# A change to a kernel

A Trainium2 kernel in raw Bass. Each change is traced through the code before it is run; then its result is given, and at the end why.

## The inputs

From the reference program:

~~~python
kernel_name = 'mk_xattn_ffn_d2_seqx_r8_77def8'
~~~

The reference program's inputs, by name, type and shape:

~~~text
x: float32 [4, 512, 128]
ctx_1024: float32 [4, 32, 128]
mask_BxS2_bk0: bool [4, 32]
L0_xattn_qkv_w: float32 [384, 128]
L0_xattn_qkv_b: float32 [384]
L0_xattn_sa_out_w: float32 [128, 128]
L0_xattn_sa_out_b: float32 [128]
L0_xattn_in_proj_w: float32 [384, 128]
L0_xattn_in_proj_b: float32 [384]
L0_xattn_mha_out_w: float32 [128, 128]
L0_xattn_mha_out_b: float32 [128]
L0_xattn_lin1_w: float32 [512, 128]
L0_xattn_lin1_b: float32 [512]
L0_xattn_lin2_w: float32 [128, 512]
L0_xattn_lin2_b: float32 [128]
L0_xattn_ln1_g: float32 [128]
L0_xattn_ln1_b: float32 [128]
L0_xattn_ln2_g: float32 [128]
L0_xattn_ln2_b: float32 [128]
L0_xattn_ln3_g: float32 [128]
L0_xattn_ln3_b: float32 [128]
L0_ffn_gate_w: float32 [128, 8]
L0_ffn_gate_b: float32 [8]
L0_ffn_w1: float32 [8, 128, 128]
L0_ffn_b1: float32 [8, 128]
L0_ffn_w2: float32 [8, 128, 128]
L0_ffn_b2: float32 [8, 128]
L1_xattn_ln_x_w: float32 [128]
L1_xattn_ln_x_b: float32 [128]
L1_xattn_ln_l_w: float32 [128]
L1_xattn_ln_l_b: float32 [128]
L1_xattn_Wq: float32 [128, 512]
L1_xattn_Wkv: float32 [128, 1024]
L1_xattn_q_scale: float32 [64]
L1_xattn_k_scale: float32 [64]
L1_xattn_Wo: float32 [512, 128]
L1_xattn_ln_o_w: float32 [128]
L1_xattn_ln_o_b: float32 [128]
L1_ffn_gate_weight: float32 [32, 128]
L1_ffn_e_score_correction_bias: float32 [32]
L1_ffn_experts_gate_up: float32 [32, 128, 128]
L1_ffn_experts_down: float32 [32, 128, 64]
L1_ffn_shared_gate_w: float32 [128, 128]
L1_ffn_shared_up_w: float32 [128, 128]
L1_ffn_shared_down_w: float32 [128, 128]
~~~

## The kernel

This version passes the check below. Parts that the changes do not touch are left out, as marked.

~~~python
from contextlib import ExitStack
import concourse.bass as bass
from concourse import mybir
F32, F16, BF16, U8 = mybir.dt.float32, mybir.dt.float16, mybir.dt.bfloat16, mybir.dt.uint8
ALU = mybir.AluOpType
ACT = mybir.ActivationFunctionType
AX = mybir.AxisListType
P = 128
B, S, M = 4, 512, 32
NT = S // P
H0, D0 = 8, 16
FF = 512
FC = FF // P
E0, K0 = 8, 2
H1, D1 = 8, 64
INNER = H1 * D1
PAIRS = H1 // 2
HG = P // M
E1, I1 = 32, 64
EP = E1 // 2
PLANES = EP + 1
NG, TG, K1 = 8, 4, 6
GS = E1 // NG
ROUTE_SCALE = 2.5
SIM_SCALE = 8.0
EPS = 1e-5
L2_EPS = 1e-12
SENT = -3.0e38
PICK = 3.0e38
MASKED = 1.0e30
EXP_ROOM = 80.0
WS = 2.0 ** 10
AS = 2.0 ** 6
DS = 1.0 / (WS * AS)
QS = 2.0 ** 8
LNS = (6, 2)
PARTS = 3
SLAB_A = [("ident", P), ("head_of_row", H0),
# ... lines 39 to 42 left out
SLAB_B = [("lin2T", FC * P), ("gate_w", E0), ("w2", E0 * P), ("Wo", PAIRS * P),
          ("route_wT", E1), ("downT", EP * P), ("sh_downT", P)]
SLAB_S = [("lin1T", FF), ("w1", E0 * P), ("Wk", INNER), ("Wv", INNER), ("Wq", INNER)]
SLAB_G = [("gateT", EP * P), ("upT", EP * P)]
SLAB_H = [("sh_gateT", P), ("sh_upT", P)]
ROWS = [("ln3_g", P), ("ln3_b", P), ("lno_w", P), ("lno_b", P), ("gate_b", E0), ("route_b", E1),
        ("qs_row", D1), ("ks_row", D1)]
LAYER0 = (["x_stats", "x_norm", "x_turn", "fold", "fold_back", "n1_norm", "n1_turn", "q0", "scores", "exp0",
           "probs", "probs_turn", "ca", "ca_back", "n2_norm", "n2_turn"] + [("lin1", k) for k in range(FC)] +
          ["lin2", "lin2_back", "n3_norm", "y_stats", "y_norm", "y_turn", "gate0", "comb0_turn"] +
          [("expert", e) for e in range(E0)] + ["moe_out", "moe_back", "lat_norm", "lat_turn"])
ATTN = []
for _g in range(H1 // HG):
    ATTN.append(("ctx", _g, 0))
    ATTN += [("own", _h, _kt) for _h in range(_g * HG, (_g + 1) * HG) for _kt in range(NT)]
NS = len(ATTN)
LAG = 2
TILES = [[("qk_rows", 0)], [], [("v_rows", 0), ("l2norm", 0)]]
for _k in range(1, NT):
    TILES += [[("halves", _k - 1), ("qk_rows", _k)], [("turn_A", _k - 1)],
              [("turn_B", _k - 1), ("v_rows", _k), ("l2norm", _k)]]
TILES += [[("halves", NT - 1)], [("turn_A", NT - 1)], [("turn_B", NT - 1)]]
PAIR_AT = [14, 23, 32, NS + LAG - 1]
LAYER1 = ([("attn", n) for n in range(NS + LAG + 2)] +
          ["wo", "wo_back", "no_norm", "z_stats", "z_norm", "z_turn", "route", "route_pick", "comb1_turn"] +
          [("ffn", p) for p in range(PLANES)] + ["ffn_out", "ffn_back"])
EARLY = [0, 0, 3, 4, 5, 5, 8, 9, 10, 11, 12, 15, 16, 18, 18, 21, 22, 23, 24, 25, 26, 27, 27, 28, 29, 32, 33, 36]
LATE = [("attn", NS + LAG), ("attn", NS + LAG + 1), "wo", "wo_back", "no_norm", "z_stats", "z_turn", "route",
        "route_pick", "route_pick", ("ffn", 0), ("ffn", 2)]
PROLOGUE = [("set_up", 0)]
for _step in LAYER0:
    PROLOGUE.append(_step)
    if _step in ("fold", "q0", "ca_back", "lin2"):
        PROLOGUE.append(("set_up", 1 + ("fold", "q0", "ca_back", "lin2").index(_step)))
def merged():
    at = {}
    def put(after, stream, steps):
        at.setdefault(after, []).extend((stream, s) for s in steps)
    experts = LAYER0.index(("expert", 0))
    for at_attn, step in zip(EARLY, LAYER0[:experts], strict=True):
        put(("attn", at_attn), 0, [step])
    for after, step in zip(LATE, LAYER0[experts:], strict=True):
        put(after, 0, [step])
    for p, steps in zip(range(3, PLANES), TILES[:-1], strict=True):
        put(("ffn", p), 2, steps)
    put("ffn_back", 2, TILES[-1])
    return [s for x in LAYER1 for s in [(1, x)] + at.get(x, [])]
BODY = merged()
def width(cols):
    return sum(n for _, n in cols)
def offsets(cols):
    at, out = 0, {}
    for name, n in cols:
        out[name] = (at, n)
        at += n
    return out
def two_layer_kernel(nc, x, ctx_in, mask, slab_a, slab_b, slab_s, slab_g, slab_h, rows, b2_in, sel0_in, sel1_in,
                     out):
    with ExitStack() as stack:
        def sb(name, shape, dt=F32):
            return stack.enter_context(nc.sbuf_tensor("s_" + name, shape, dt))
        def sem(name):
            return stack.enter_context(nc.semaphore(name))
        def sem2(name):
            return [sem(f"{name}_layer{hf}") for hf in range(2)]
        X0 = sb("X0", [P, NT * P])
        X = sb("X", [P, 2, NT * P])
        Y = sb("Y", [P, NT * P])
# ... lines 111 to 153 left out
        WA, WB = sb("WA", [P, width(SLAB_A)]), sb("WB", [P, width(SLAB_B)])
        RW = sb("RW", [P, width(ROWS)])
        WH = sb("WH", [P, width(SLAB_H)])
        halves = sb("halves", [P, 2, width(SLAB_S) + width(SLAB_G) + width(SLAB_H)], F16)
        WSP = vt[:, :, :, :].rearrange("p t a d -> p (t a d)")[:, 0:width(SLAB_S)]
        WG = big[:, :, :, :].rearrange("p k h s -> p (k h s)").bitcast(F32)[:, 0:width(SLAB_G)]
# ... lines 160 to 164 left out
        def W(name, k=None, n=P):
            return where[name] if k is None else where[name][:, k * n:(k + 1) * n]
        def W16(name, part, k=0, n=P):
            at = split_at[name][0] + k * n
            return halves[:, part, at:at + n]
        PIECES = [("lin1T", 0, FF), ("w1", 0, E0 * P), ("Wk", 0, INNER), ("Wv", 0, INNER), ("Wq", 0, INNER)]
# ... lines 171 to 176 left out
        b2 = sb("b2", [PARTS * E0, P])
        b2r = sb("b2r", [PARTS * E0, P])
        b2p = sb("b2p", [PARTS * E0, PARTS, P], BF16)
# ... lines 180 to 200 left out
        sqc, vctx, kcn = fr[:, 0, :], fr[:, 1, :], fr[:, 2, :]
        PS = stack.enter_context(nc.psum_tensor("PS", [P, 8, 512], F32))
        TR, MM, SA, SB_ = 0, 1, 2, 3
        def bank(hf, which):
            return PS[:, 4 * hf + which, :]
        ctx_loaded, wa_in, ws_in, wb_in, wg_in, small_in = (sem(n) for n in (
            "ctx_loaded", "wa_in", "ws_in", "wb_in", "wg_in", "small_in"))
        x_loaded, x0_free, y_ready, stored = (sem(n) for n in ("x_loaded", "x0_free", "y_ready", "stored"))
        su_pe, su_act, su_dve, su_pool = (sem(n) for n in ("su_pe", "su_act", "su_dve", "su_pool"))
        high_done, low_done = sem("high_done"), sem("low_done")
        dve_step, pool_step = sem("dve_step"), sem("pool_step")
        staged0, staged1 = sem("staged0"), sem("staged1")
        stats_ready, rstd_ready, nrm_ready, nrmT_psum, feat_ready, split_ready = (sem2(n) for n in (
            "stats_ready", "rstd_ready", "nrm_ready", "nrmT_psum", "feat_ready", "split_ready"))
        prod_psum, res_ready, resT_psum = (sem2(n) for n in ("prod_psum", "res_ready", "resT_psum"))
        q0_psum, q0_ready, score_psum, centred, exped, rec_ready, probs_ready, probT_psum, pT0_ready, pT1_ready = (
            sem(n) for n in ("q0_psum", "q0_ready", "score_psum", "centred", "exped", "rec_ready", "probs_ready",
                             "probT_psum", "pT0_ready", "pT1_ready"))
        lin1_psum, hid_ready = sem("lin1_psum"), sem("hid_ready")
        gate_psum, comb_ready, combT_psum, combT_ready = (sem2(n) for n in (
            "gate_psum", "comb_ready", "combT_psum", "combT_ready"))
        h_psum, w0_psum, relu_ready, gated, down_done, moe_ready = (sem(n) for n in (
            "h_psum", "w0_psum", "relu_ready", "gated", "down_done", "moe_ready"))
        x_moved = sem("x_moved")
        qk_psum, v_psum, sq_ready, ssq_ready, rn_ready, qk_used, low_ready = (sem(n) for n in (
            "qk_psum", "v_psum", "sq_ready", "ssq_ready", "rn_ready", "qk_used", "low_ready"))
        high_qk = sem("high_qk")
        v_ready, qT_psum, kA_psum, kB_psum, qT_ready, kA_ready, kB_ready = (sem(n) for n in (
            "v_ready", "qT_psum", "kA_psum", "kB_psum", "qT_ready", "kA_ready", "kB_ready"))
        sim_psum, exp_done, pv_done, head_psum, head_out, pair_ready = (sem(n) for n in (
            "sim_psum", "exp_done", "pv_done", "head_psum", "head_out", "pair_ready"))
        wo_ready, sig_ready = sem("wo_ready"), sem("sig_ready")
        g_psum, u_psum, w1_psum, silu_ready, u_gated, act_ready, ffn_down, ffn_ready = (sem(n) for n in (
            "g_psum", "u_psum", "w1_psum", "silu_ready", "u_gated", "act_ready", "ffn_down", "ffn_ready"))
        block = stack.enter_context(nc.Block())
        @block.sync
        def _(sp):
            def batch(dram, b):
                return dram[bass.ds(b, 1)].rearrange("o (p t) f -> p (o t f)", p=P)
# ... lines 240 to 242 left out
            sp.dma_start(WSP, slab_s).then_inc(ws_in, 16)
            sp.dma_start(RW[:, :], rows[0, :].partition_broadcast(P)).then_inc(small_in, 16)
            sp.dma_start(maskb[:, :], mask).then_inc(small_in, 16)
            sp.dma_start(b2[:, :], b2_in).then_inc(small_in, 16)
            sp.dma_start(sel0[:, :], sel0_in).then_inc(small_in, 16)
            sp.dma_start(sel1[:, :], sel1_in).then_inc(small_in, 16)
            sp.dma_start(WB[:, :], slab_b).then_inc(wb_in, 16)
            sp.dma_start(WG, slab_g).then_inc(wg_in, 16)
# ... lines 251 to 264 left out
        def _(pe):
            mm = nc.tensor.matmul
            def turn(dst, src):
                for t in range(NT):
                    last = nc.tensor.transpose(dst[:, t * P:(t + 1) * P], src[:, t * P:(t + 1) * P], ident)
                return last
            def mm3(dst, stat_parts, mov_parts, start=True, stop=True):
                mm(dst, stat_parts[0], mov_parts[0], start=start, stop=False)
                mm(dst, stat_parts[0], mov_parts[1], start=False, stop=False)
                return mm(dst, stat_parts[1], mov_parts[0], start=False, stop=stop)
            def set_up(part):
                if part == 0:
                    pe.wait_ge(ctx_loaded, 16)
                    pe.wait_ge(wa_in, 16)
                    nc.tensor.transpose(PS[:, 4, 0:P], ctx_tok, ident).then_inc(su_pe, 1)
                    mm(PS[:, 5, 0:P], W("sa_wv"), W("sa_oT"), start=True, stop=True).then_inc(su_pe, 1)
                    mm(PS[:, 6, 0:1], W("sa_oT"), W("sa_bv"), start=True, stop=True).then_inc(su_pe, 1)
                    pe.wait_ge(su_act, 1)
                    mm(PS[:, 7, 0:P], W("wkT"), memT, start=True, stop=True)
                    mm(PS[:, 7, P:2 * P], W("wvT"), memT, start=True, stop=True).then_inc(su_pe, 1)
                    pe.wait_ge(su_dve, 2)
                    nc.tensor.transpose(PS[:, 4, 0:P], ctx_nrm, ident).then_inc(su_pe, 1)
                elif part == 2:
                    pe.wait_ge(su_dve, 3)
                    pe.wait_ge(su_act, 2)
                    for k in range(2 * B):
                        last = mm(PS[:, 5 + k // 4, k % 4 * P:(k % 4 + 1) * P], Vb_all[:, k * P:(k + 1) * P],
                                  W("mha_oT"), start=True, stop=True)
                    last.then_inc(su_pe, 1)
                elif part == 3:
                    pe.wait_ge(ws_in, 16)
                    pe.wait_ge(su_act, 3)
                    mm(PS[:, 7, :], ctx_nT, W("Wk"), start=True, stop=True).then_inc(su_pe, 1)
                    mm(PS[:, 4, :], ctx_nT, W("Wv"), start=True, stop=True).then_inc(su_pe, 1)
                elif part == 4:
                    pe.wait_ge(small_in, 80)
                    pe.wait_ge(su_dve, 5)
                    pe.wait_ge(su_act, 4)
                    for s in range(2):
                        dst = PS[:, 5 + s, :].bitcast(F16).rearrange("p (h k) -> p h k", k=P)
                        for h in range(H1):
                            last = nc.tensor.transpose(dst[:, h, :], k16[:, h, s * D1:s * D1 + P], id16[:, :])
                    last.then_inc(su_pe, 1)
            def layer0(step, b):
                name, k = step if isinstance(step, tuple) else (step, 0)
                def tokens_to_features(n, turned, dst):
                    pe.wait_ge(nrm_ready[0], b * LNS[0] + n)
                    turn(bank(0, dst), nrm[:, 0, :]).then_inc(nrmT_psum[0], 1)
                def features_to_tokens(n):
                    pe.wait_ge(res_ready[0], b * 3 + n)
                    turn(bank(0, TR), res[:, 0, :]).then_inc(resT_psum[0], 1)
                if name == "x_turn":
                    tokens_to_features(1, 1, MM)
                elif name == "fold":
                    pe.wait_ge(feat_ready[0], b * 5 + 1)
                    pe.wait_ge(su_act, 2)
                    mm(bank(0, SA), foldT[:, :], feat[:, 0, :], start=True, stop=True).then_inc(prod_psum[0], 1)
                elif name == "fold_back":
                    features_to_tokens(1)
                elif name == "n1_turn":
                    tokens_to_features(2, 2, MM)
                elif name == "q0":
# ... lines 327 to 374 left out
                elif name == "comb0_turn":
                    pe.wait_ge(comb_ready[0], b + 1)
                    dst = bank(0, SB_).bitcast(BF16)
                    for t in range(NT):
                        last = nc.tensor.transpose(dst[0:PARTS * E0, t * P:(t + 1) * P],
                                                   part0[:, t, :, :].rearrange("p k e -> p (k e)"), idb[:, :])
                    last.then_inc(combT_psum[0], 1)
                elif name in ("expert", "moe_out"):
                    e = k if name == "expert" else E0
                    if e < E0:
                        if e == 0:
                            pe.wait_ge(split_ready[0], b * 3 + 2)
                            pe.wait_ge(low_done, 2)
                        if e >= 2:
                            pe.wait_ge(relu_ready, b * E0 + e - 1)
                        mm3(bank(0, (TR, MM)[e % 2]), [W16("w1", s, e) for s in range(2)],
                            [xh[:, :], xl[:, :]]).then_inc(h_psum, 1)
                    if e == 0:
                        pe.wait_ge(combT_ready[0], b + 1)
                        pe.wait_ge(su_dve, 7)
                        for s in range(PARTS):
                            mm(bank(0, SB_), b2p[:, s, :], comb0T[:, :], start=(s == 0), stop=False)
                    else:
                        pe.wait_ge(gated, b * E0 + e)
                        mm(bank(0, SB_), W("w2", e - 1), er[:, 2 + (e - 1) % 2, :], start=False, stop=(e == E0))\
                            .then_inc(down_done, 1)
                    if e < E0:
                        mm(bank(0, SA), sel0[:, e * P:(e + 1) * P], comb0T[:, :], start=True, stop=True)\
                            .then_inc(w0_psum, 1)
# ... lines 404 to 408 left out
            def tiles(step, b):
                name, k = step
                n = b * NT + k + 1
                lat = [z[:, k * P:(k + 1) * P] for z in (lath, latl)]
                def turn16(which, src, at):
                    dst = bank(0, which).bitcast(F16).rearrange("p (h k) -> p h k", k=P)
                    for h in range(H1):
                        last = nc.tensor.transpose(dst[:, h, :], src[:, h, at:at + P], id16[:, :])
                    return last
                if name == "qk_rows":
                    if k == 0:
                        pe.wait_ge(split_ready[0], b * 3 + 3)
                        pe.wait_ge(low_done, len(PIECES))
                    else:
                        pe.wait_ge(qk_used, n - 1)
                    mm3(bank(0, MM), lat, [W16("Wq", s, 0, INNER) for s in range(2)])
                    mm3(bank(0, SA), lat, [W16("Wk", s, 0, INNER) for s in range(2)]).then_inc(qk_psum, 1)
                elif name == "v_rows":
                    if k > 0:
                        pe.wait_ge(kA_ready, n - 1)
                    mm3(bank(0, SB_), lat, [W16("Wv", s, 0, INNER) for s in range(2)]).then_inc(v_psum, 1)
                elif name == "turn_A":
                    pe.wait_ge(low_ready, n)
                    if k > 0:
                        pe.wait_ge(kB_ready, n - 1)
                    turn16(TR, q16, 0).then_inc(qT_psum, 1)
                    pe.wait_ge(v_ready, n)
                    turn16(SB_, k16, 0).then_inc(kA_psum, 1)
                elif name == "turn_B":
                    pe.wait_ge(qT_ready, n)
                    turn16(TR, k16, D1).then_inc(kB_psum, 1)
            def layer1(step, b):
                name, k = step if isinstance(step, tuple) else (step, 0)
                def values(n):
                    kind, h, kt = ATTN[n]
                    pe.wait_ge(exp_done, b * NS + n + 1)
                    if kind == "ctx":
                        return
                    if kt == 0 and h >= 2:
                        pe.wait_ge(head_out, b * H1 + h - 1)
                    mm(bank(1, SA + h % 2), vt[:, kt, h // 2, D1 * (h % 2):D1 * (h % 2) + P], pr[:, kt, :],
                       start=(kt == 0), stop=False).then_inc(pv_done, 1)
                    if kt == NT - 1:
                        mm(bank(1, SA + h % 2), vc[:, h, :], pc[:, h // HG, :], start=False, stop=True)\
                            .then_inc(head_psum, 1)
# ... lines 454 to 515 left out
                        mm(bank(1, SB_), W("downT", p - 1) if p <= EP else W("sh_downT"),
                           fr[:, 2 + (p - 1) % 2, :], start=(p == 1), stop=(p == PLANES)).then_inc(ffn_down, 1)
                    if p < EP:
                        mm(bank(1, SA), sel1[:, p * P:(p + 1) * P], comb1T[:, :], start=True, stop=True)\
                            .then_inc(w1_psum, 1)
                elif name == "ffn_back":
                    pe.wait_ge(ffn_ready, b + 1)
                    turn(bank(1, TR), res[:, 1, :]).then_inc(resT_psum[1], 1)
            for step in PROLOGUE:
                set_up(step[1]) if step[0] == "set_up" else layer0(step, 0)
            for step in sum(TILES, []):
                tiles(step, 0)
            with pe.Fori(0, B - 1) as i:
                for stream, step in BODY:
                    (layer0, layer1, tiles)[stream](step, i if stream == 1 else i + 1)
            for step in LAYER1:
                layer1(step, B - 1)
        @block.scalar
        def _(act):
            def copy(dst, src, scale=1.0):
                return nc.scalar.activation(dst, src, ACT.Copy, scale=scale)
            def affine(dst, src, scale, bias):
                return nc.scalar.activation(dst, src, ACT.Identity, bias=bias, scale=scale)
            def set_up(part):
                if part == 0:
                    act.wait_ge(su_pe, 1)
                    copy(memT, PS[:, 4, 0:P]).then_inc(su_act, 1)
                    act.wait_ge(su_pe, 2)
                    copy(foldT[:, :], PS[:, 5, 0:P]).then_inc(su_act, 1)
                    act.wait_ge(su_pe, 5)
                    affine(ctx_nT, PS[:, 4, 0:P], W("lnx_w"), W("lnx_b")).then_inc(su_act, 1)
                elif part == 2:
                    act.wait_ge(su_pe, 6)
                    copy(Vp_all[:, :, :, :].rearrange("p b h c -> p (b h) c"),
                         PS[:, 5:7, :].rearrange("p a (h c) -> p (a h) c", c=P)).then_inc(su_act, 1)
                elif part == 3:
                    act.wait_ge(su_pe, 7)
                    nc.scalar.activation(sqc, PS[:, 7, :], ACT.Square).then_inc(su_act, 1)
                    act.wait_ge(su_pe, 8)
                    copy(vctx, PS[:, 4, :]).then_inc(su_act, 1)
            def split_high(n):
                nm, c0, cols = PIECES[n]
                if nm in dict(SLAB_G) or nm in dict(SLAB_H):
                    act.wait_ge(wg_in, 32)
                else:
                    act.wait_ge(ws_in, 16)
                at = split_at[nm][0] + c0
                copy(halves[:, 0, at:at + cols], W(nm)[:, c0:c0 + cols], WS).then_inc(high_done, 1)
            def layer0(step, b):
                name, k = step if isinstance(step, tuple) else (step, 0)
                def features_out(n, scale=None, bias=None, scaled_at=None, high=None):
                    act.wait_ge(nrmT_psum[0], b * 5 + n)
                    src, dst = bank(0, MM), feat[:, 0, :]
                    last = copy(dst, src) if scale is None else affine(dst, src, scale, bias)
                    if high is not None:
                        last = copy(high, src, AS) if scale is None else \
                            affine(high, src, scaled[:, scaled_at:scaled_at + 1],
                                   scaled[:, scaled_at + 1:scaled_at + 2])
                    last.then_inc(feat_ready[0], 1)
                if name == "x_turn":
                    features_out(1)
                elif name == "n1_turn":
                    features_out(2, W("ln1_g"), W("ln1_b"))
                elif name == "q0":
                    act.wait_ge(q0_psum, b + 1)
                    affine(q0T[:, :], bank(0, SA), 1.0, W("bq")).then_inc(q0_ready, 1)
                elif name == "exp0":
                    act.wait_ge(centred, b + 1)
                    nc.scalar.activation(sc, sc, ACT.Exp, scale=float(D0) ** -0.5).then_inc(exped, 1)
                elif name == "probs_turn":
                    act.wait_ge(probT_psum, b + 1)
                    copy(pT[:, 0, :], bank(0, SA)).then_inc(pT0_ready, 1)
                elif name == "n2_turn":
                    features_out(3, W("ln2_g"), W("ln2_b"), 0, xh[:, :])
                elif name == "lin1":
                    act.wait_ge(lin1_psum, b * FC + k + 1)
                    nc.scalar.activation(hT[:, k, :], bank(0, (SA, SB_, TR, MM)[k]), ACT.Relu,
                                         bias=W("lin1_b")[:, k:k + 1], scale=DS).then_inc(hid_ready, 1)
                elif name == "y_turn":
                    features_out(4, high=xh[:, :])
                elif name == "comb0_turn":
                    act.wait_ge(combT_psum[0], b + 1)
                    copy(comb0T[:, :], bank(0, SB_).bitcast(BF16)[0:PARTS * E0, 0:S]).then_inc(combT_ready[0], 1)
                elif name == "expert":
                    act.wait_ge(h_psum, b * E0 + k + 1)
                    if k >= 2:
                        act.wait_ge(gated, b * E0 + k - 1)
                    nc.scalar.activation(er[:, k % 2, :], bank(0, (TR, MM)[k % 2]), ACT.Relu,
                                         bias=W("b1")[:, k:k + 1], scale=DS).then_inc(relu_ready, 1)
                elif name == "moe_out":
                    act.wait_ge(down_done, b * E0 + E0)
                    copy(res[:, 0, :], bank(0, SB_)).then_inc(moe_ready, 1)
                elif name == "lat_turn":
                    features_out(5, W("lnl_w"), W("lnl_b"), 2, lath[:, :])
            def tiles(step, b):
                name, k = step
                n = b * NT + k + 1
                at = slice(k * P, (k + 1) * P)
                if name == "qk_rows":
                    act.wait_ge(qk_psum, n)
                    if k > 0:
                        act.wait_ge(ssq_ready, n - 1)
                    nc.scalar.activation(sq, PS[:, MM:SB_, :], ACT.Square).then_inc(sq_ready, 1)
                elif name == "v_rows":
                    act.wait_ge(v_psum, n)
                    v4 = bank(0, SB_).rearrange("p (a h d) -> p a h d", h=2, d=D1)
                    for hh in range(2):
                        last = copy(vt[:, k, :, 2 * hh * D1:(2 * hh + 1) * D1], v4[:, :, hh, :], DS)
                    last.then_inc(v_ready, 1)
                elif name == "turn_A":
                    act.wait_ge(qT_psum, n)
                    copy(qT[:, :, at], bank(0, TR).bitcast(F16).rearrange("p (h k) -> p h k", k=P))\
                        .then_inc(qT_ready, 1)
                    act.wait_ge(kA_psum, n)
                    copy(kA[:, :, at], bank(0, SB_).bitcast(F16).rearrange("p (h k) -> p h k", k=P))\
                        .then_inc(kA_ready, 1)
            def layer1(step, b):
# ... lines 633 to 667 left out
                elif name == "comb1_turn":
                    act.wait_ge(combT_psum[1], b + 1)
                    copy(comb1T[:, :], bank(1, SB_).bitcast(BF16)[0:PARTS * E1, 0:S]).then_inc(combT_ready[1], 1)
                elif name == "ffn":
                    act.wait_ge(g_psum, b * PLANES + k + 1)
                    if k >= 2:
                        act.wait_ge(act_ready, b * PLANES + k - 1)
                    nc.scalar.activation(fr[:, k % 2, :], bank(1, TR), ACT.Silu, scale=DS).then_inc(silu_ready, 1)
                elif name == "ffn_out":
                    act.wait_ge(ffn_down, b * PLANES + PLANES)
                    copy(res[:, 1, :], bank(1, SB_)).then_inc(ffn_ready, 1)
            for n, step in enumerate(PROLOGUE):
                set_up(step[1]) if step[0] == "set_up" else layer0(step, 0)
                if n % 2 and n // 2 < len(PIECES):
                    split_high(n // 2)
            for step in sum(TILES, []):
                tiles(step, 0)
            with act.Fori(0, B - 1) as i:
                for stream, step in BODY:
                    (layer0, layer1, tiles)[stream](step, i if stream == 1 else i + 1)
            for step in LAYER1:
                layer1(step, B - 1)
        @block.gpsimd
        def _(pool):
            g = nc.gpsimd
            steps = [0]
            def then(ins):
                steps[0] += 1
                ins.then_inc(pool_step, 1)
                pool.wait_ge(pool_step, steps[0])
            def set_up(part):
                if part == 0:
                    g.memset(mhalf[:, :], -0.5)
                    then(g.memset(eps_row[:, :], EPS))
                    pool.wait_ge(su_dve, 1)
                    then(g.tensor_scalar(ve[:, 1, 0:1], mv[:, 1, 0, 1:2], EPS, None, ALU.add))
                    g.tensor_tensor(rstd[:, 1, 0:1], ve[:, 1, 0:1], mhalf[:, 0:1], ALU.pow)\
                        .then_inc(su_pool, 1)
                elif part == 1:
                    for tile_ in (rt0, top0, grp, topg, cand, top1):
                        g.memset(tile_[:, :, :], SENT)
                elif part == 2:
                    g.memset(kc[:, :, :, :], 0.0)
                    then(g.memset(vc[:, :, :], 0.0))
                    for j in range(HG):
                        r = D1 * (1 - j % 2)
                        then(g.memset(vc[j * M:(j + 1) * M, j:H1:HG, r:r + D1], 1.0))
                elif part == 3:
                    pool.wait_ge(su_dve, 4)
                    then(g.tensor_tensor(nn[:, 0:H1], ssq[:, 0:H1], mhalf[:, 0:H1], ALU.pow))
                    g.tensor_scalar(rn[:, 0:H1], nn[:, 0:H1], 1.0 / L2_EPS, QS, ALU.min, ALU.mult)\
                        .then_inc(su_pool, 1)
                elif part == 4:
                    pool.wait_ge(su_dve, 6)
            def rsqrt_var(hf, b, n, twice=False):
                pool.wait_ge(stats_ready[hf], b * LNS[hf] + n)
                var = mv[:, hf, :, 1]
                then(g.tensor_tensor(ve[:, hf, :], var, eps_row[:, :], ALU.add))
                ins = g.tensor_tensor(rstd[:, hf, :], ve[:, hf, :], mhalf[:, 0:NT], ALU.pow)
                if twice:
                    then(ins)
                    then(g.tensor_tensor(tmp4[:, :], rstd[:, hf, :], rstd[:, hf, :], ALU.mult))
                    then(g.tensor_tensor(tmp4[:, :], tmp4[:, :], var, ALU.mult))
                    then(g.tensor_tensor(tmp4[:, :], tmp4[:, :], eps_row[:, :], ALU.add))
                    then(g.tensor_tensor(ve[:, hf, :], tmp4[:, :], mhalf[:, 0:NT], ALU.pow))
                    ins = g.tensor_tensor(rstd[:, hf, :], rstd[:, hf, :], ve[:, hf, :], ALU.mult)
                ins.then_inc(rstd_ready[hf], 1)
            def layer0(step, b):
                norms = {"x_stats": 1, "fold_back": 2, "ca_back": 3, "lin2_back": 4, "y_stats": 5, "moe_back": 6}
                if step in norms:
                    rsqrt_var(0, b, norms[step], twice=(step == "moe_back"))
                elif step == "exp0":
                    if isinstance(b, int):
                        pool.wait_ge(su_act, 4)
                    g.tensor_copy(Vp[:, :, :].rearrange("p h f -> p (h f)").unsqueeze(1),
                                  Vp_all[:, bass.ds(b, 1), :, :].rearrange("p o h f -> p o (h f)"))\
                        .then_inc(staged0, 1)
                elif step == "probs":
                    pool.wait_ge(rec_ready, b + 1)
                    p3 = sc.rearrange("p (g m) -> p g m", m=M)
                    g.tensor_tensor(p3, p3, hrec[:, :].unsqueeze(2).broadcast_to([P, NT * H0, M]), ALU.mult)\
                        .then_inc(probs_ready, 1)
            def tiles(step, b):
                name, k = step
                if name == "qk_rows":
                    pool.wait_ge(ssq_ready, b * NT + k + 1)
                    then(g.tensor_tensor(nn[:, :], ssq[:, :], mhalf[:, :], ALU.pow))
                    g.tensor_scalar(rn[:, :], nn[:, :], DS / L2_EPS, QS, ALU.min, ALU.mult).then_inc(rn_ready, 1)
                    then(g.tensor_copy(kc[:, :, k:H1:HG, k * M:(k + 1) * M].rearrange("p s g m -> p (s g) m")
                                       .unsqueeze(2),
                                       kc_all[:, :, k:H1:HG, bass.ds(b, 1), :].rearrange("p s g o m -> p (s g) o m")))
                    r = D1 * (k % 2)
                    then(g.tensor_copy(vc[k * M:(k + 1) * M, k:H1:HG, r:r + D1].unsqueeze(1),
                                       vc_all[k * M:(k + 1) * M, bass.ds(b, 1), :, :]))
                    if k == NT - 1:
                        g.tensor_copy(mb[:, :], mbias[:, bass.ds(b, 1)]).then_inc(staged1, 1)
            def layer1(step, b):
                name, k = step if isinstance(step, tuple) else (step, 0)
                if name == "wo_back":
                    rsqrt_var(1, b, 1)
                elif name == "z_stats":
                    rsqrt_var(1, b, 2)
            def end_of_pass():
                pool.wait_ge(pool_step, steps[0])
                pool.sem_clear(pool_step)
                steps[0] = 0
            for step in PROLOGUE:
                set_up(step[1]) if step[0] == "set_up" else layer0(step, 0)
            pool.wait_ge(low_done, len(PIECES))
            then(g.memset(vt[:, :, :, D1:2 * D1].rearrange("p t a d -> p (t a) d"), 1.0))
            for step in sum(TILES, []):
                tiles(step, 0)
            end_of_pass()
            with pool.Fori(0, B - 1) as i:
                for stream, step in BODY:
                    (layer0, layer1, tiles)[stream](step, i if stream == 1 else i + 1)
                end_of_pass()
            for step in LAYER1:
                layer1(step, B - 1)
        @block.vector
        def _(dve):
            v = nc.vector
            steps = [0]
            def then(ins):
                steps[0] += 1
                ins.then_inc(dve_step, 1)
                dve.wait_ge(dve_step, steps[0])
            def three_parts(parts, value, rest):
                then(v.tensor_copy(parts[0], value))
                then(v.tensor_tensor(rest, value, parts[0], ALU.subtract))
                then(v.tensor_copy(parts[1], rest))
                then(v.tensor_tensor(rest, rest, parts[1], ALU.subtract))
                return v.tensor_copy(parts[2], rest)
            def set_up(part):
                if part == 0:
                    dve.wait_ge(ctx_loaded, 16)
                    then(v.bn_stats(stat[:, 1, 0, :], ctx_tok))
                    v.bn_aggr(mv[:, 1, 0, :], stat[:, 1, 0, :]).then_inc(su_dve, 1)
                    dve.wait_ge(su_dve, 1)
                    dve.wait_ge(su_pool, 1)
                    v.tensor_scalar(ctx_nrm, ctx_tok, mv[:, 1, 0, 0:1], rstd[:, 1, 0:1],
                                    ALU.subtract, ALU.mult).then_inc(su_dve, 1)
                    dve.wait_ge(wa_in, 16)
                    v.tensor_copy(id16[:, :], ident)
                    v.tensor_copy(idb[:, :], ident)
                    at = offsets(SLAB_A)["ln2_g"][0]
                    v.tensor_scalar(scaled[:, :], WA[:, at:at + 4], AS, None, ALU.mult)
                    dve.wait_ge(su_pe, 3)
                    then(v.tensor_scalar(fold_b[:, :], PS[:, 6, 0:1], W("sa_b"), None, ALU.add))
                elif part == 1:
                    dve.wait_ge(su_pe, 4)
                    v.tensor_scalar(kT0, PS[:, 7, 0:P], W("bk"), None, ALU.add)
                    then(v.tensor_scalar(vT0, PS[:, 7, P:2 * P], W("bv"), None, ALU.add))
                    heads = W("head_of_row").unsqueeze(1).unsqueeze(3).broadcast_to([P, B, H0, M])
                    for src, dst in ((kT0, Kb_all[:, :, :].rearrange("p b (h m) -> p b h m", m=M)),
                                     (vT0, Vb_all.rearrange("p (b h m) -> p b h m", b=B, m=M))):
                        last = v.tensor_tensor(dst, src.rearrange("p (b m) -> p b m", m=M).unsqueeze(2).broadcast_to(
                            [P, B, H0, M]), heads, ALU.mult)
                    last.then_inc(su_dve, 1)
                elif part == 3:
                    dve.wait_ge(su_act, 5)
                    v.tensor_reduce(ssq[:, 0:H1], sqc.rearrange("p (h d) -> p h d", d=D1), AX.X, ALU.add)\
                        .then_inc(su_dve, 1)
                    dve.wait_ge(su_pool, 2)
                    k3 = kcn.rearrange("p (h d) -> p h d", d=D1)
                    then(v.tensor_tensor(k3, PS[:, 7, :].rearrange("p (h d) -> p h d", d=D1),
                                         rn[:, 0:H1].unsqueeze(2).broadcast_to([P, H1, D1]), ALU.mult))
                    v.tensor_copy(k16[:, :, 2 * D1:3 * D1], k3)
                    then(v.tensor_copy(k16[:, :, 0:D1], k3))
                    v.tensor_tensor(k16[:, :, D1:2 * D1], k3, k16[:, :, 0:D1], ALU.subtract).then_inc(su_dve, 1)
                    dve.wait_ge(su_act, 6)
                    vh = vctx.rearrange("p (h d) -> p h d", d=D1)
                    for b in range(B):
                        for j in range(HG):
                            v.tensor_copy(vc_all[j * M:(j + 1) * M, b, :, :], vh[b * M:(b + 1) * M, j:H1:HG, :])
                elif part == 4:
                    dve.wait_ge(small_in, 80)
                    then(v.tensor_tensor(qks_row[:, :], W("qs_row"), W("ks_row"), ALU.mult))
                    then(v.tensor_reduce(shift[:, :], qks_row[:, :], AX.X, ALU.max, apply_absolute_value=True))
                    then(v.tensor_scalar(shift[:, :], shift[:, :], SIM_SCALE, -EXP_ROOM, ALU.mult, ALU.add))
                    v.tensor_scalar(mbias[:, :], maskb[:, :], 1.0, MASKED, ALU.subtract, ALU.mult)
                    then(v.tensor_scalar(shift[:, :], shift[:, :], 0.0, -1.0, ALU.max, ALU.mult))
                    then(v.tensor_scalar(mbias[:, :], mbias[:, :], shift[:, :], None, ALU.add))
                    dve.wait_ge(su_pe, 9)
                    for s in range(2):
                        last = v.tensor_copy(kc_all[:, s, :, :, :].rearrange("p h b m -> p (h b m)"),
                                             PS[:, 5 + s, :].bitcast(F16))
                    last.then_inc(su_dve, 1)
                    three_parts([b2p[:, s, :] for s in range(PARTS)], b2[:, :], b2r[:, :]).then_inc(su_dve, 1)
                    dve.wait_ge(su_dve, 7)
            def end_of_pass():
                dve.wait_ge(dve_step, steps[0])
                dve.sem_clear(dve_step)
                steps[0] = 0
            def split_low(n):
                nm, c0, cols = PIECES[n]
                at = split_at[nm][0] + c0
                dve.wait_ge(high_done, n + 1)
                v.scalar_tensor_tensor(halves[:, 1, at:at + cols], W(nm)[:, c0:c0 + cols], WS,
                                       halves[:, 0, at:at + cols], ALU.mult, ALU.subtract).then_inc(low_done, 1)
            def by_tile(src):
                return [src[:, t * P:(t + 1) * P] for t in range(NT)]
            def stats(hf, src):
                for t in range(NT):
                    last = v.bn_stats(stat[:, hf, t, :], by_tile(src)[t])
                then(last)
                for t in range(NT):
                    last = v.bn_aggr(mv[:, hf, t, :], stat[:, hf, t, :])
                last.then_inc(stats_ready[hf], 1)
            def normalise(hf, b, n, src):
                dve.wait_ge(stats_ready[hf], b * LNS[hf] + n)
                dve.wait_ge(rstd_ready[hf], b * LNS[hf] + n)
                for t in range(NT):
                    last = v.tensor_scalar(nrm[:, hf, t * P:(t + 1) * P], by_tile(src)[t], mv[:, hf, t, 0:1],
                                           rstd[:, hf, t:t + 1], ALU.subtract, ALU.mult)
                last.then_inc(nrm_ready[hf], 1)
            def with_row(data, row, op):
                d3 = data.rearrange("p (t f) -> p t f", f=P)
                return v.tensor_tensor(d3, d3, W(row).unsqueeze(1).broadcast_to([P, NT, P]), op)
            def token_affine(hf, b, n, gain, base):
                dve.wait_ge(nrm_ready[hf], b * LNS[hf] + n)
                then(with_row(nrm[:, hf, :], gain, ALU.mult))
                return v.tensor_tensor(X[:, hf, :], base, nrm[:, hf, :], ALU.add)
            def add_residual(b, n, which, bias):
                dve.wait_ge(prod_psum[0], b * 3 + n)
                v.scalar_tensor_tensor(res[:, 0, :], bank(0, which), bias, feat[:, 0, :], ALU.add, ALU.add)\
                    .then_inc(res_ready[0], 1)
            def low_part(hf, dst, high, ready):
                dve.wait_ge(feat_ready[hf], ready)
                v.scalar_tensor_tensor(dst, feat[:, hf, :], AS, high, ALU.mult, ALU.subtract)\
                    .then_inc(split_ready[hf], 1)
            def pick(k, values, n, mx, top, hit):
                for t in range(NT):
                    last = v.max(mx[:, t, :], values[:, t, 0:n])
                then(last)
                then(v.tensor_copy(top[:, :, 0:k], mx[:, :, 0:k]))
                for t in range(NT):
                    last = v.match_replace(hit[:, t, 0:n + 8 - k], top[:, t, :], values[:, t, 0:n + 8 - k], PICK)
                then(last)
            def layer0(step, b):
                name, k = step if isinstance(step, tuple) else (step, 0)
                if name == "x_stats":
# ... lines 910 to 943 left out
                elif name == "lin1":
                    if k == 0:
                        if isinstance(b, int):
                            dve.wait_ge(small_in, 80)
                        with_row(X0[:, :], "ln3_b", ALU.add)
                elif name == "lin2":
# ... lines 950 to 986 left out
            def next_residual():
                then(v.tensor_copy(X[:, 1, :], X[:, 0, :]))
            def tiles(step, b):
                name, k = step
                n = b * NT + k + 1
                q3, k3 = (qk[:, a, :].rearrange("p (h d) -> p h d", d=D1) for a in range(2))
                if name == "qk_rows":
                    dve.wait_ge(sq_ready, n)
                    v.tensor_reduce(ssq[:, :], sq.rearrange("p a (h d) -> p (a h) d", d=D1), AX.X, ALU.add)\
                        .then_inc(ssq_ready, 1)
                elif name == "l2norm":
                    dve.wait_ge(rn_ready, n)
                    for a in range(2):
                        last = v.tensor_tensor(
                            (q3, k3)[a], bank(0, (MM, SA)[a]).rearrange("p (h d) -> p h d", d=D1),
                            rn[:, a * H1:(a + 1) * H1].unsqueeze(2).broadcast_to([P, H1, D1]), ALU.mult)
                    last.then_inc(qk_used, 1)
                elif name == "halves":
                    dve.wait_ge(qk_used, n)
                    if k > 0:
                        dve.wait_ge(kB_psum, n - 1)
                    v.tensor_copy(k16[:, :, 2 * D1:3 * D1], k3)
                    v.tensor_copy(k16[:, :, 0:D1], k3)
                    then(v.tensor_tensor(q3, q3, qks_row[:, :].unsqueeze(1).broadcast_to([P, H1, D1]), ALU.mult))
                    v.tensor_tensor(k16[:, :, D1:2 * D1], k3, k16[:, :, 0:D1], ALU.subtract)
                    then(v.tensor_copy(q16[:, :, 0:D1], q3))
                    v.tensor_tensor(q16[:, :, D1:2 * D1], q3, q16[:, :, 0:D1], ALU.subtract).then_inc(low_ready, 1)
                elif name == "turn_B":
                    dve.wait_ge(kB_psum, n)
                    v.tensor_copy(kB[:, :, k * P:(k + 1) * P], bank(0, TR).bitcast(F16).rearrange(
                        "p (h k) -> p h k", k=P)).then_inc(kB_ready, 1)
            s4 = sfc[:, :, :].rearrange("p t (g s) -> p t g s", s=GS)
            def layer1(step, b):
# ... lines 1020 to 1079 left out
                elif name == "ffn_back":
                    dve.wait_ge(resT_psum[1], b * 2 + 2)
                    last = isinstance(b, int) and b == B - 1
                    if last:
                        dve.wait_ge(stored, 16 * (B - 1))
                    v.tensor_tensor(Y[:, :], bank(1, TR), X[:, 1, :], ALU.add).then_inc(y_ready, 1)
                    if not last:
                        dve.wait_ge(y_ready, b + 1)
                        next_residual()
            for n, step in enumerate(PROLOGUE):
                set_up(step[1]) if step[0] == "set_up" else layer0(step, 0)
                if n % 2 and n // 2 < len(PIECES):
                    split_low(n // 2)
            for step in sum(TILES, []):
                tiles(step, 0)
            next_residual()
            end_of_pass()
            with dve.Fori(0, B - 1) as i:
                for stream, step in BODY:
                    (layer0, layer1, tiles)[stream](step, i if stream == 1 else i + 1)
                end_of_pass()
            for step in LAYER1:
                layer1(step, B - 1)
def kernel(**inputs):
# ... lines 1104 to 1109 left out
    def col(v):
        return np.ascontiguousarray(np.asarray(v).reshape(-1, P).T)
    def chunks(m):
        return m.reshape(-1, P, m.shape[1]).transpose(1, 0, 2).reshape(P, -1)
    qkv_w, qkv_b, in_w, in_b = (a["L0_xattn_" + n] for n in ("qkv_w", "qkv_b", "in_proj_w", "in_proj_b"))
    gu = a["L1_ffn_experts_gate_up"]
    part = {
        "ident": np.eye(P, dtype=f32),
        "head_of_row": (np.arange(P)[:, None] // D0 == np.arange(H0)[None]).astype(f32),
        "sa_b": col(a["L0_xattn_sa_out_b"]), "sa_bv": col(qkv_b[2 * P:]),
        "ln1_g": col(a["L0_xattn_ln1_g"]), "ln1_b": col(a["L0_xattn_ln1_b"]),
        "bq": col(in_b[:P]), "bk": col(in_b[P:2 * P]), "bv": col(in_b[2 * P:]),
# ... lines 1122 to 1148 left out
    arrays = {
        "x": a["x"], "ctx": a["ctx_1024"], "mask": np.tile(a["mask_BxS2_bk0"].T, (HG, 1)),
        **dict(zip(("slab_a", "slab_b", "slab_s", "slab_g", "slab_h"), slabs)),
        "rows": np.concatenate([part[n] for n, _ in ROWS])[None], "b2": np.tile(a["L0_ffn_b2"], (PARTS, 1)),
        "sel0": np.tile(sel0, (PARTS, 1)).astype(bf16), "sel1": np.tile(sel1, (PARTS, 1)).astype(bf16),
# ... lines 1154 to 1157 left out
    args = [nc.dram_tensor(k, v.shape, mybir.dt.from_np(v.dtype), kind="ExternalInput").ap()
            for k, v in arrays.items()]
    args.append(nc.dram_tensor("out", (B, S, P), F32, kind="ExternalOutput").ap())
# ... lines 1161 to 1163 left out
~~~

## The check

Each version is built for the chip and then run in the instruction-level simulator with its race detector on. The run must end, and the outputs must be finite and agree with the reference within bounds. A version can fail by a data race, a semaphore race, a deadlock, NaN or inf, wrong values, a read of memory that it has not written, or a refusal by the build. The simulator fills memory that was never written with NaN and refuses most reads of bytes that still belong to an earlier tile.

## Change 1, to the kernel above

~~~diff
--- before.py
+++ after.py
@@ -69,11 +69,13 @@
 EARLY = [0, 0, 3, 4, 5, 5, 8, 9, 10, 11, 12, 15, 16, 18, 18, 21, 22, 23, 24, 25, 26, 27, 27, 28, 29, 32, 33, 36]
 LATE = [("attn", NS + LAG), ("attn", NS + LAG + 1), "wo", "wo_back", "no_norm", "z_stats", "z_turn", "route",
         "route_pick", "route_pick", ("ffn", 0), ("ffn", 2)]
-PROLOGUE = [("set_up", 0)]
-for _step in LAYER0:
-    PROLOGUE.append(_step)
-    if _step in ("fold", "q0", "ca_back", "lin2"):
-        PROLOGUE.append(("set_up", 1 + ("fold", "q0", "ca_back", "lin2").index(_step)))
+BEHIND = {"fold": [("split", 0)], "n1_turn": [("set_up", 1)], "q0": [("set_up", 2)], "scores": [("split", 1)],
+          "n2_norm": [("set_up", 3)], ("lin1", 1): [("split", 2)], ("lin1", 2): [("split", 3)],
+          ("lin1", 3): [("set_up", 4)], "gate0": [("split", 4)],
+          ("expert", 0): [("split", 5)], ("expert", 1): [("split", 6)], ("expert", 2): [("split", 7)],
+          ("expert", 3): [("split", 8)], ("expert", 4): [("split", 9), ("split", 10)],
+          ("expert", 6): [("set_up", 5)]}
+PROLOGUE = [("set_up", 0)] + [s for step in LAYER0 for s in [step] + BEHIND.get(step, [])]
 def merged():
     at = {}
     def put(after, stream, steps):
@@ -207,6 +209,7 @@
             "ctx_loaded", "wa_in", "ws_in", "wb_in", "wg_in", "small_in"))
         x_loaded, x0_free, y_ready, stored = (sem(n) for n in ("x_loaded", "x0_free", "y_ready", "stored"))
         su_pe, su_act, su_dve, su_pool = (sem(n) for n in ("su_pe", "su_act", "su_dve", "su_pool"))
+        b2_ready = sem("b2_ready")
         high_done, low_done = sem("high_done"), sem("low_done")
         dve_step, pool_step = sem("dve_step"), sem("pool_step")
         staged0, staged1 = sem("staged0"), sem("staged1")
@@ -298,6 +301,7 @@
                     mm(PS[:, 4, :], ctx_nT, W("Wv"), start=True, stop=True).then_inc(su_pe, 1)
                 elif part == 4:
                     pe.wait_ge(small_in, 80)
+                elif part == 5:
                     pe.wait_ge(su_dve, 5)
                     pe.wait_ge(su_act, 4)
                     for s in range(2):
@@ -391,7 +395,7 @@
                             [xh[:, :], xl[:, :]]).then_inc(h_psum, 1)
                     if e == 0:
                         pe.wait_ge(combT_ready[0], b + 1)
-                        pe.wait_ge(su_dve, 7)
+                        pe.wait_ge(b2_ready, 1)
                         for s in range(PARTS):
                             mm(bank(0, SB_), b2p[:, s, :], comb0T[:, :], start=(s == 0), stop=False)
                     else:
@@ -522,7 +526,10 @@
                     pe.wait_ge(ffn_ready, b + 1)
                     turn(bank(1, TR), res[:, 1, :]).then_inc(resT_psum[1], 1)
             for step in PROLOGUE:
-                set_up(step[1]) if step[0] == "set_up" else layer0(step, 0)
+                if step[0] == "set_up":
+                    set_up(step[1])
+                elif step[0] != "split":
+                    layer0(step, 0)
             for step in sum(TILES, []):
                 tiles(step, 0)
             with pe.Fori(0, B - 1) as i:
@@ -676,10 +683,13 @@
                 elif name == "ffn_out":
                     act.wait_ge(ffn_down, b * PLANES + PLANES)
                     copy(res[:, 1, :], bank(1, SB_)).then_inc(ffn_ready, 1)
-            for n, step in enumerate(PROLOGUE):
-                set_up(step[1]) if step[0] == "set_up" else layer0(step, 0)
-                if n % 2 and n // 2 < len(PIECES):
-                    split_high(n // 2)
+            for step in PROLOGUE:
+                if step[0] == "set_up":
+                    set_up(step[1])
+                elif step[0] == "split":
+                    split_high(step[1])
+                else:
+                    layer0(step, 0)
             for step in sum(TILES, []):
                 tiles(step, 0)
             with act.Fori(0, B - 1) as i:
@@ -717,7 +727,7 @@
                     then(g.tensor_tensor(nn[:, 0:H1], ssq[:, 0:H1], mhalf[:, 0:H1], ALU.pow))
                     g.tensor_scalar(rn[:, 0:H1], nn[:, 0:H1], 1.0 / L2_EPS, QS, ALU.min, ALU.mult)\
                         .then_inc(su_pool, 1)
-                elif part == 4:
+                elif part == 5:
                     pool.wait_ge(su_dve, 6)
             def rsqrt_var(hf, b, n, twice=False):
                 pool.wait_ge(stats_ready[hf], b * LNS[hf] + n)
@@ -772,7 +782,10 @@
                 pool.sem_clear(pool_step)
                 steps[0] = 0
             for step in PROLOGUE:
-                set_up(step[1]) if step[0] == "set_up" else layer0(step, 0)
+                if step[0] == "set_up":
+                    set_up(step[1])
+                elif step[0] != "split":
+                    layer0(step, 0)
             pool.wait_ge(low_done, len(PIECES))
             then(g.memset(vt[:, :, :, D1:2 * D1].rearrange("p t a d -> p (t a) d"), 1.0))
             for step in sum(TILES, []):
@@ -828,6 +841,7 @@
                     dve.wait_ge(su_act, 5)
                     v.tensor_reduce(ssq[:, 0:H1], sqc.rearrange("p (h d) -> p h d", d=D1), AX.X, ALU.add)\
                         .then_inc(su_dve, 1)
+                elif part == 4:
                     dve.wait_ge(su_pool, 2)
                     k3 = kcn.rearrange("p (h d) -> p h d", d=D1)
                     then(v.tensor_tensor(k3, PS[:, 7, :].rearrange("p (h d) -> p h d", d=D1),
@@ -842,6 +856,9 @@
                             v.tensor_copy(vc_all[j * M:(j + 1) * M, b, :, :], vh[b * M:(b + 1) * M, j:H1:HG, :])
                 elif part == 4:
                     dve.wait_ge(small_in, 80)
+                    three_parts([b2p[:, s, :] for s in range(PARTS)], b2[:, :], b2r[:, :]).then_inc(b2_ready, 1)
+                elif part == 5:
+                    dve.wait_ge(small_in, 80)
                     then(v.tensor_tensor(qks_row[:, :], W("qs_row"), W("ks_row"), ALU.mult))
                     then(v.tensor_reduce(shift[:, :], qks_row[:, :], AX.X, ALU.max, apply_absolute_value=True))
                     then(v.tensor_scalar(shift[:, :], shift[:, :], SIM_SCALE, -EXP_ROOM, ALU.mult, ALU.add))
@@ -853,8 +870,6 @@
                         last = v.tensor_copy(kc_all[:, s, :, :, :].rearrange("p h b m -> p (h b m)"),
                                              PS[:, 5 + s, :].bitcast(F16))
                     last.then_inc(su_dve, 1)
-                    three_parts([b2p[:, s, :] for s in range(PARTS)], b2[:, :], b2r[:, :]).then_inc(su_dve, 1)
-                    dve.wait_ge(su_dve, 7)
             def end_of_pass():
                 dve.wait_ge(dve_step, steps[0])
                 dve.sem_clear(dve_step)
@@ -1086,10 +1101,13 @@
                     if not last:
                         dve.wait_ge(y_ready, b + 1)
                         next_residual()
-            for n, step in enumerate(PROLOGUE):
-                set_up(step[1]) if step[0] == "set_up" else layer0(step, 0)
-                if n % 2 and n // 2 < len(PIECES):
-                    split_low(n // 2)
+            for step in PROLOGUE:
+                if step[0] == "set_up":
+                    set_up(step[1])
+                elif step[0] == "split":
+                    split_low(step[1])
+                else:
+                    layer0(step, 0)
             for step in sum(TILES, []):
                 tiles(step, 0)
             next_residual()
~~~

### Trace

1. The diff, hunk by hunk.
 - Hunk 1: `PROLOGUE` is rebuilt from `BEHIND`. Set_up 1 goes behind `n1_turn`, 2 behind `q0`, 3 behind `n2_norm`, 4 behind `("lin1", 3)`, and a new part 5 behind `("expert", 6)`. Splits 0..10 become steps, spread from `fold` to `("expert", 4)`.
 - Hunk 2: a new semaphore, `b2_ready`.
 - Hunk 3: PE part 4 keeps only `wait_ge(small_in, 80)`. The k16 turns into banks 5 and 6 go to part 5.
 - Hunk 4: PE expert 0 waits `b2_ready` 1 in place of `su_dve` 7.
 - Hunks 5, 6, 8 and 12: the four prologue loops dispatch on the step's name. PE and Pool skip "split", ACT runs `split_high`, DVE runs `split_low`.
 - Hunk 7: Pool's wait on `su_dve` 6 goes to part 5.
 - Hunk 9: DVE gets a new `elif part == 4:` in the middle of the old part 3, before `dve.wait_ge(su_pool, 2)`.
 - Hunk 10: under the existing DVE `elif part == 4:`, `three_parts` for b2p is added with an increment of `b2_ready`. A new `elif part == 5:` takes the shift, mbias and kc_all work.
 - Hunk 11: the old `three_parts` with its `su_dve` increment, and the wait on `su_dve` 7, go.

2. Split order. `split_low(n)` waits `high_done` n + 1, and ACT issues `split_high` at the same place of the same list in the order 0..10. The eleven numbers in `BEHIND` cover `PIECES` if it has 11 entries; five are printed, the rest left out. Does a consumer come too early? Experts wait `low_done` 2, which is splits 0 (lin1T) and 1 (w1), placed behind `fold` and `scores`, both before the experts. `split_high(0)` waits `ws_in` 16, and the sync queue issues that load without depending on compute. This closes on the waits.

3. Counts of `su_pe`. Part 0 gives 5, part 2 the sixth, part 3 the seventh and eighth, part 5 the ninth. DVE's `wait_ge(su_pe, 9)` now stands in its part 5. The number still matches its producer.

4. Counts of `su_act`. Part 0 gives 3, part 2 the fourth (`Vp_all`), part 3 the fifth (`sqc`) and sixth (`vctx`). Pool's `exp0` waits 4, and ACT's set_up 2 comes behind `q0`, before `exp0`. PE part 5 waits `su_act` 4 before it overwrites banks 5 and 6, which ACT's `Vp_all` copy reads. No bank conflict is left there.

5. Counts of `su_dve`. Part 0 gives 2, part 1 the third, part 3 (the `ssq` reduce) the fourth, and the moved lines (the k16 low part) the fifth. The kc_all copy in part 5 gives the sixth, which meets Pool's `wait_ge(su_dve, 6)`. Nothing in the printed code waits for a seventh any more.

6. Bank 7 and bank 4 between parts 3 and 4. PE part 3 writes `PS[:, 7, :]` and `PS[:, 4, :]`; DVE reads bank 7 later, after lin1. Is either overwritten between? The printed layer0 steps use `bank(0, ...)`, which is banks 0..3, and PE part 4 now writes nothing. ACT's read of bank 7 for `sqc` precedes the DVE read through `su_act` 5, `su_dve` 4, `su_pool` 2. The split of part 3 is ordered.

7. The loads that `small_in` guards. PE's `wait_ge(small_in, 80)` in part 4 still precedes `sel0` in expert 0. On DVE, `lin1` with k = 0 waits `small_in` 80 by itself, before `ln3_b`. DVE part 5 waits again. Five DMAs of 16 each give 80, so the full count is a complete landing.

8. DVE's chain of branches after hunks 9 and 10, read top to bottom:
 - `if part == 0`, `elif part == 1`, `elif part == 3` (wait `su_act` 5, the reduce),
 - `elif part == 4` (wait `su_pool` 2, `k3`, k16, then `vc_all`),
 - `elif part == 4` (wait `small_in` 80, `three_parts(...).then_inc(b2_ready, 1)`),
 - `elif part == 5`.

 Can the second `part == 4` arm run? The chain is one Python `if`/`elif`, evaluated while the kernel is traced. `set_up(4)` takes the first matching arm and leaves. `set_up` is called once per part, from the prologue only. So the second arm emits no instruction: the b2p split is absent from DVE's stream, and so is the increment.

9. Does anything else increment `b2_ready`? The name is created by hunk 2, so unchanged lines that are left out cannot use it. Its uses are hunk 2, PE's wait in hunk 4 and the increment in hunk 10, which step 8 found to be dead. Its value stays 0.

10. The waiter, followed by hand. PE reaches `("expert", 0)` with b = 0. It waits `split_ready[0]` 2 and `low_done` 2, issues the first `mm3` with `h_psum` to 1, waits `combT_ready[0]` 1, then `pe.wait_ge(b2_ready, 1)` on 0. PE's stream is in order, so `w0_psum` for e = 0, expert 1 and part 5 never issue.
 - ACT does the relu of expert 0 and split 5, then stops in expert 1 on `h_psum` 2.
 - Pool stops at the latest at part 5 on `su_dve` 6: that increment needs DVE past `su_pe` 9, which PE's part 5 would have given.
 - DVE's expert lines are left out, but no engine can raise `b2_ready` whatever they do.

11. Could an earlier fault pre-empt this? b2p is unwritten, yet the matmul that reads it stands behind the blocked wait, so no unwritten read occurs. The aliases of `vt` and `big` are declared in lines partly left out; the printed order gives no earlier conflict, since tiles and layer1 come after the prologue.

12. Weighing: the split of part 3, the counts and the banks hold on the printed lines. The duplicated `part == 4` condition is met on every schedule and leaves PE waiting on a semaphore that has no producer. The forecast is a deadlock at expert 0 of the prologue, reported by the simulator.

Verdict before the run: it deadlocks (chance of passing: 2 in 100).

### Result

The version deadlocked.

~~~text
DeadlockException: Deadlock detected!
simulate(): machine quiescent with 44 timeline(s) still parked — deadlock:
  core 0 I-227: parked on SemWait { wait: SyncWait { sync_type: semaphore, id: 114, ant_name: Some("b2_ready"), wait_mode: sem_ge_imm, wait_value: Some(1), wait_reg: None }, receive_overhead_ns: 29 }
  core 0 I-2366: parked on SemWait { wait: SyncWait { sync_type: semaphore, id: 159, ant_name: Some("h_psum"), wait_mode: sem_ge_imm, wait_value: Some(2), wait_reg: None }, receive_overhead_ns: 8 }
~~~

## Why change 1 failed

Another version passed the same check. Against the failing version:

~~~diff
--- before.py
+++ after.py
@@ -854,7 +854,6 @@
                     for b in range(B):
                         for j in range(HG):
                             v.tensor_copy(vc_all[j * M:(j + 1) * M, b, :, :], vh[b * M:(b + 1) * M, j:H1:HG, :])
-                elif part == 4:
                     dve.wait_ge(small_in, 80)
                     three_parts([b2p[:, s, :] for s in range(PARTS)], b2[:, :], b2r[:, :]).then_inc(b2_ready, 1)
                 elif part == 5:
~~~

Hunk 9 of the change starts a new `elif part == 4:` before `dve.wait_ge(su_pool, 2)` in DVE's `set_up`, while the older `elif part == 4:` stays below it, and hunk 10 puts `three_parts(...).then_inc(b2_ready, 1)` under that older arm. Python takes the first matching arm, so `set_up(4)` emits only the k3, k16 and `vc_all` work. The b2p split and the only increment of `b2_ready` never enter DVE's stream.

The semaphore stays at 0, and PE at expert 0 issues `pe.wait_ge(b2_ready, 1)`, as the message shows for I-227. PE has issued one expert matmul group, so `h_psum` is 1. I-2366 waits for 2, which is likely ACT's `act.wait_ge(h_psum, b * E0 + k + 1)` at k = 1.

The repair deletes the second `elif part == 4:`. The `small_in` wait and the split then follow the `vc_all` copies in the one arm, before DVE's later steps, and the increment exists: a cure, not a silenced check.

The rule comes from the code: an `elif` chain runs one arm. A chip would be harmed too, though that is not run: the Trainium skill's page on debugging hangs names unsatisfiable semaphore waits as a usual cause of a kernel hang.

The trace in hindsight. Step 8 decided it, by reading DVE's chain from the top and finding two arms with `part == 4`; step 9 drew the value 0 from it. Step 10 named both printed waits: PE on `b2_ready` 1 and ACT "in expert 1 on `h_psum` 2". The recounts hold: `su_pe` 9, `su_act` 6, `su_dve` 6 and `small_in` 80. Steps 2, 6 and 11 rested partly on left-out lines: six entries of `PIECES`, parts of layer0, and the aliases. The pass of the repaired version, which keeps those hunks, settles these doubts for the simulator only. No second fault was named.

To carry over. When a change renumbers or splits the arms of an `if`/`elif` chain that emits instructions per engine, read the whole chain for a repeated condition, and check that every new wait has an increment in an arm that can be reached.
